# Per-pair staging of the bias columns in small SBUF tiles, and simpler ordering for the phase-move DMAs

A Trainium2 kernel in raw Bass, reviewed for correctness before it was run.

## The reference

~~~python
import numpy as np
import jax
import jax.numpy as jnp
def _softmax(x, axis=-1):
    return jax.nn.softmax(x, axis=axis)
def _gelu(x):
    return jax.nn.gelu(x, approximate=True)
def _silu(x):
    return jax.nn.silu(x)
def _sigmoid(x):
    return jax.nn.sigmoid(x)
def _layernorm(x, axis=-1, eps=1e-05):
    m = jnp.mean(x, axis=axis, keepdims=True)
    v = jnp.var(x, axis=axis, keepdims=True)
    return (x - m) / jnp.sqrt(v + eps)
def _scatter_add(tgt, idx, src, axis=0):
    return tgt.at[idx].add(src)
def _segment_sum(src, seg, n):
    return jax.ops.segment_sum(src, seg, n)
kernel_name = 'mk_cond_resid_d4_seqx_r2_d6897f'
def setup_inputs(seed: int=0):
    np.random.seed(seed)
    _w = jnp.asarray
    def _rec_inputs():
        import jax
        import jax.numpy as jnp
        _rk = jax.random.key(seed)
        x = -0.000125 + 0.9999 * jax.random.normal(jax.random.fold_in(_rk, 1), (32, 128, 2048), jnp.float32)
        _lenS = 128 - jax.random.randint(jax.random.fold_in(_rk, 7), (32,), 0, max(1, 128 // 4) + 1, jnp.int32)
        _lenS2 = 128 - jax.random.randint(jax.random.fold_in(_rk, 8), (32,), 0, max(1, 128 // 4) + 1, jnp.int32)
        cond_128 = 0.0061147 + 1.02565 * jax.random.normal(jax.random.fold_in(_rk, 11), (32, 128), jnp.float32)
        fside_S_0 = -0.022604 + 0.987366 * jax.random.normal(jax.random.fold_in(_rk, 12), (128,), jnp.float32)
        return (x, cond_128, fside_S_0)
    x, cond_128, fside_S_0 = _rec_inputs()
    def _L0_cond_setup():
        import jax, jax.numpy as jnp
        import numpy as np
        from jax import lax
        N, C_IN, L = (32, 128, 2048)
        C_OUT, K, GROUPS = (128, 9, 4)
        C_DIM, PAD, STRIDE = (128, 4, 1)
        key = jax.random.key(seed)
        k1, k2, k3, k4, k5 = jax.random.split(key, 5)
        x = jax.random.normal(k1, (N, C_IN, L), dtype=jnp.float32)
        c = jax.random.normal(k2, (N, C_DIM), dtype=jnp.float32)
        weight = jax.random.normal(k3, (C_OUT, C_IN // GROUPS, K), dtype=jnp.float32)
        c_weight = jax.random.normal(k4, (C_OUT, C_DIM), dtype=jnp.float32)
        bias = jax.random.normal(k5, (C_OUT,), dtype=jnp.float32)
        return {'x': x, 'c': c, 'weight': weight, 'c_weight': c_weight, 'bias': bias}
    _L0_cond_all = _L0_cond_setup()
    _L0_cond_in = {k: v for k, v in _L0_cond_all.items() if k in ('weight', 'c_weight')}
    del _L0_cond_all
    def _L1_cond_setup():
        import jax, jax.numpy as jnp
        import numpy as np
        K = 8
        T = 1.0
        D_EMBD = 128
        IN_C = 128
        OUT_C = 128
        BS = 32
        H = 2048
        HID = 128
        key = jax.random.key(seed)
        ks = jax.random.split(key, 10)
        s = lambda fan_in: 1.0 / np.sqrt(fan_in)
        return {'x': jax.random.normal(ks[0], (BS, IN_C, H), dtype=jnp.float32), 'embedding': jax.random.normal(ks[1], (BS, D_EMBD), dtype=jnp.float32), 'W0': jax.random.normal(ks[2], (D_EMBD, HID), dtype=jnp.float32) * s(D_EMBD), 'b0': jnp.zeros((HID,), dtype=jnp.float32), 'W1': jax.random.normal(ks[3], (HID, HID), dtype=jnp.float32) * s(HID), 'b1': jnp.zeros((HID,), dtype=jnp.float32), 'W2': jax.random.normal(ks[4], (HID, K), dtype=jnp.float32) * s(HID), 'b2': jnp.zeros((K,), dtype=jnp.float32), 'weight': jax.random.normal(ks[5], (K, OUT_C, IN_C, 1), dtype=jnp.float32) * s(IN_C), 'bias_k': jax.random.normal(ks[6], (K, OUT_C), dtype=jnp.float32) * 0.1}
    _L1_cond_all = _L1_cond_setup()
    _L1_cond_in = {k: v for k, v in _L1_cond_all.items() if k in ('W0', 'b0', 'W1', 'b1', 'W2', 'b2', 'weight', 'bias_k')}
    del _L1_cond_all
    def _L2_cond_setup():
        import jax, jax.numpy as jnp
        import numpy as np
        from jax import lax
        N, C_IN, L = (32, 128, 2048)
        C_OUT, K, GROUPS = (128, 9, 4)
        C_DIM, PAD, STRIDE = (128, 4, 1)
        key = jax.random.key(seed)
        k1, k2, k3, k4, k5 = jax.random.split(key, 5)
        x = jax.random.normal(k1, (N, C_IN, L), dtype=jnp.float32)
        c = jax.random.normal(k2, (N, C_DIM), dtype=jnp.float32)
        weight = jax.random.normal(k3, (C_OUT, C_IN // GROUPS, K), dtype=jnp.float32)
        c_weight = jax.random.normal(k4, (C_OUT, C_DIM), dtype=jnp.float32)
        bias = jax.random.normal(k5, (C_OUT,), dtype=jnp.float32)
        return {'x': x, 'c': c, 'weight': weight, 'c_weight': c_weight, 'bias': bias}
    _L2_cond_all = _L2_cond_setup()
    _L2_cond_in = {k: v for k, v in _L2_cond_all.items() if k in ('weight', 'c_weight')}
    del _L2_cond_all
    def _L3_cond_setup():
        import jax, jax.numpy as jnp
        import numpy as np
        K = 8
        T = 1.0
        D_EMBD = 128
        IN_C = 128
        OUT_C = 128
        BS = 32
        H = 2048
        HID = 128
        key = jax.random.key(seed)
        ks = jax.random.split(key, 10)
        s = lambda fan_in: 1.0 / np.sqrt(fan_in)
        return {'x': jax.random.normal(ks[0], (BS, IN_C, H), dtype=jnp.float32), 'embedding': jax.random.normal(ks[1], (BS, D_EMBD), dtype=jnp.float32), 'W0': jax.random.normal(ks[2], (D_EMBD, HID), dtype=jnp.float32) * s(D_EMBD), 'b0': jnp.zeros((HID,), dtype=jnp.float32), 'W1': jax.random.normal(ks[3], (HID, HID), dtype=jnp.float32) * s(HID), 'b1': jnp.zeros((HID,), dtype=jnp.float32), 'W2': jax.random.normal(ks[4], (HID, K), dtype=jnp.float32) * s(HID), 'b2': jnp.zeros((K,), dtype=jnp.float32), 'weight': jax.random.normal(ks[5], (K, OUT_C, IN_C, 1), dtype=jnp.float32) * s(IN_C), 'bias_k': jax.random.normal(ks[6], (K, OUT_C), dtype=jnp.float32) * 0.1}
    _L3_cond_all = _L3_cond_setup()
    _L3_cond_in = {k: v for k, v in _L3_cond_all.items() if k in ('W0', 'b0', 'W1', 'b1', 'W2', 'b2', 'weight', 'bias_k')}
    del _L3_cond_all
    return {'x': x, 'cond_128': cond_128, 'fside_S_0': fside_S_0, 'L0_cond_weight': _L0_cond_in['weight'], 'L0_cond_c_weight': _L0_cond_in['c_weight'], 'L1_cond_W0': _L1_cond_in['W0'], 'L1_cond_b0': _L1_cond_in['b0'], 'L1_cond_W1': _L1_cond_in['W1'], 'L1_cond_b1': _L1_cond_in['b1'], 'L1_cond_W2': _L1_cond_in['W2'], 'L1_cond_b2': _L1_cond_in['b2'], 'L1_cond_weight': _L1_cond_in['weight'], 'L1_cond_bias_k': _L1_cond_in['bias_k'], 'L2_cond_weight': _L2_cond_in['weight'], 'L2_cond_c_weight': _L2_cond_in['c_weight'], 'L3_cond_W0': _L3_cond_in['W0'], 'L3_cond_b0': _L3_cond_in['b0'], 'L3_cond_W1': _L3_cond_in['W1'], 'L3_cond_b1': _L3_cond_in['b1'], 'L3_cond_W2': _L3_cond_in['W2'], 'L3_cond_b2': _L3_cond_in['b2'], 'L3_cond_weight': _L3_cond_in['weight'], 'L3_cond_bias_k': _L3_cond_in['bias_k']}
def reference(x, cond_128, fside_S_0, L0_cond_weight, L0_cond_c_weight, L1_cond_W0, L1_cond_b0, L1_cond_W1, L1_cond_b1, L1_cond_W2, L1_cond_b2, L1_cond_weight, L1_cond_bias_k, L2_cond_weight, L2_cond_c_weight, L3_cond_W0, L3_cond_b0, L3_cond_W1, L3_cond_b1, L3_cond_W2, L3_cond_b2, L3_cond_weight, L3_cond_bias_k):
    import jax
    import jax.numpy as jnp
    def _L0_cond_ref(x, c, weight, c_weight, bias):
        import jax, jax.numpy as jnp
        import numpy as np
        from jax import lax
        N, C_IN, L = (32, 128, 2048)
        C_OUT, K, GROUPS = (128, 9, 4)
        C_DIM, PAD, STRIDE = (128, 4, 1)
        out = lax.conv_general_dilated(x, weight, window_strides=(STRIDE,), padding=[(PAD, PAD)], dimension_numbers=('NCH', 'OIH', 'NCH'), feature_group_count=GROUPS)
        ctx = jnp.einsum('nd,od->no', c, c_weight)
        out = out + ctx[:, :, None] + bias[None, :, None]
        return out
    def _L1_cond_ref(x, embedding, W0, b0, W1, b1, W2, b2, weight, bias_k):
        import jax, jax.numpy as jnp
        import numpy as np
        K = 8
        T = 1.0
        D_EMBD = 128
        IN_C = 128
        OUT_C = 128
        BS = 32
        H = 2048
        HID = 128
        h = jax.nn.gelu(embedding @ W0 + b0, approximate=False)
        h = jax.nn.gelu(h @ W1 + b1, approximate=False)
        att = jax.nn.softmax((h @ W2 + b2) / T, axis=-1)
        agg_w = jnp.einsum('bk,koi->boi', att, weight[..., 0])
        agg_b = att @ bias_k
        out = jnp.einsum('boi,bih->boh', agg_w, x) + agg_b[:, :, None]
        return out
    def _L2_cond_ref(x, c, weight, c_weight, bias):
        import jax, jax.numpy as jnp
        import numpy as np
        from jax import lax
        N, C_IN, L = (32, 128, 2048)
        C_OUT, K, GROUPS = (128, 9, 4)
        C_DIM, PAD, STRIDE = (128, 4, 1)
        out = lax.conv_general_dilated(x, weight, window_strides=(STRIDE,), padding=[(PAD, PAD)], dimension_numbers=('NCH', 'OIH', 'NCH'), feature_group_count=GROUPS)
        ctx = jnp.einsum('nd,od->no', c, c_weight)
        out = out + ctx[:, :, None] + bias[None, :, None]
        return out
    def _L3_cond_ref(x, embedding, W0, b0, W1, b1, W2, b2, weight, bias_k):
        import jax, jax.numpy as jnp
        import numpy as np
        K = 8
        T = 1.0
        D_EMBD = 128
        IN_C = 128
        OUT_C = 128
        BS = 32
        H = 2048
        HID = 128
        h = jax.nn.gelu(embedding @ W0 + b0, approximate=False)
        h = jax.nn.gelu(h @ W1 + b1, approximate=False)
        att = jax.nn.softmax((h @ W2 + b2) / T, axis=-1)
        agg_w = jnp.einsum('bk,koi->boi', att, weight[..., 0])
        agg_b = att @ bias_k
        out = jnp.einsum('boi,bih->boh', agg_w, x) + agg_b[:, :, None]
        return out
    x = x + _L0_cond_ref(x, cond_128, L0_cond_weight, L0_cond_c_weight, fside_S_0)
    x = x + _L1_cond_ref(x, cond_128, L1_cond_W0, L1_cond_b0, L1_cond_W1, L1_cond_b1, L1_cond_W2, L1_cond_b2, L1_cond_weight, L1_cond_bias_k)
    x = x + _L2_cond_ref(x, cond_128, L2_cond_weight, L2_cond_c_weight, fside_S_0)
    x = x + _L3_cond_ref(x, cond_128, L3_cond_W0, L3_cond_b0, L3_cond_W1, L3_cond_b1, L3_cond_W2, L3_cond_b2, L3_cond_weight, L3_cond_bias_k)
    return x
_drawn_inputs = setup_inputs
def setup_inputs(seed=0):
    import zlib
    import numpy as np
    out = dict(_drawn_inputs(seed))
    spreads = {'L1_cond_b0': (0.0, 0.626),
     'L1_cond_b1': (0.0, 0.441),
     'L1_cond_b2': (0.0, 0.343),
     'L3_cond_b0': (0.0, 0.551),
     'L3_cond_b1': (0.0, 0.358),
     'L3_cond_b2': (0.0, 0.283)}
    factors = {'L1_cond_bias_k': 35.962, 'L3_cond_bias_k': 64.0}
    for name, (base, spread) in spreads.items():
        noise = np.random.default_rng([zlib.crc32(name.encode()), seed]).standard_normal(out[name].shape)
        drawn = base * np.exp(spread * noise) if base else spread * noise
        out[name] = jnp.asarray(drawn.astype(out[name].dtype))
    for name, factor in factors.items():
        out[name] = (out[name] * factor).astype(out[name].dtype)
    return out
~~~

## The kernel before

This version passed the check below.

~~~python
from contextlib import ExitStack
import concourse.bass as bass
from concourse import mybir
F32 = mybir.dt.float32
ALU = mybir.AluOpType
ACT = mybir.ActivationFunctionType
AX = mybir.AxisListType
P = 128
NB = 32
L = 2048
G = 4
CG = P // G
K = 9
PH = P // CG
N = L // PH
NE = 8
REACH = 3
NS = 2
PAIRS = NB // NS
MOVES = PH * G
def build(nc, t, out):
    ctx = ExitStack()
    with ctx:
        def sb(name, shape, dt=F32):
            return ctx.enter_context(nc.sbuf_tensor(name, shape, dt))
        def sem(name):
            return ctx.enter_context(nc.semaphore(name))
        cond_t = sb("cond_t", [P, NB])
        eye = sb("eye_sb", [P, P])
        fside = sb("fside_sb", [P, 1])
        toep = [sb(f"toep{l}", [P, G, PH, REACH, CG]) for l in range(2)]
        cw_t = [sb(f"cw_t{l}", [P, P]) for l in range(2)]
        w0 = [sb(f"w0_{l}", [P, P]) for l in range(2)]
        w1 = [sb(f"w1_{l}", [P, P]) for l in range(2)]
        w2 = [sb(f"w2_{l}", [P, NE]) for l in range(2)]
        b0 = [sb(f"b0_{l}", [P, 1]) for l in range(2)]
        b1 = [sb(f"b1_{l}", [P, 1]) for l in range(2)]
        b2 = [sb(f"b2_{l}", [NB, NE]) for l in range(2)]
        experts = [sb(f"experts{l}", [P, NE, P]) for l in range(2)]
        bias_k = [sb(f"bias_k{l}", [NE, P]) for l in range(2)]
        hid = [sb(f"hid{l}", [P, 2, NB]) for l in range(2)]
        logit = [sb(f"logit{l}", [NB, NE]) for l in range(2)]
        top = [sb(f"top{l}", [NB, 1]) for l in range(2)]
        expo = [sb(f"expo{l}", [NB, NE]) for l in range(2)]
        total = [sb(f"total{l}", [NB, 1]) for l in range(2)]
        att = [sb(f"att{l}", [NB, NE]) for l in range(2)]
        att_diag = [sb(f"att_diag{l}", [NB, NB, NE]) for l in range(2)]
        att_t = [sb(f"att_t{l}", [NE, NB]) for l in range(2)]
        ones = sb("ones", [NB, P])
        att_all = [sb(f"att_all{l}", [P, NB, NE]) for l in range(2)]
        biases = sb("biases", [P, NB, 3 + G])
        x_in = [sb(f"x_in{s}", [P, L]) for s in range(NS)]
        x_ph = [sb(f"x_ph{s}", [P, PH, N]) for s in range(NS)]
        conv_in = [[sb(f"conv_in{l}_{s}", [P, G, N + 2]) for s in range(NS)] for l in range(2)]
        mix_in = [[sb(f"mix_in{l}_{s}", [P, PH, N]) for s in range(NS)] for l in range(2)]
        y_out = [sb(f"y_out{s}", [P, L]) for s in range(NS)]
        prod = [sb(f"prod{l}", [P, NE, P]) for l in range(2)]
        mat = [[sb(f"mat{l}_{s}", [P, P]) for s in range(NS)] for l in range(2)]
        banks = [ctx.enter_context(nc.psum_tensor(f"bank{i}", [P, N], F32)) for i in range(8)]
        loads = []
        loads.append((cond_t, t["cond_t"]))
        for l in range(2):
            loads += [(w0[l], t[f"w0_{l}"]), (b0[l], t[f"b0_{l}"]), (w1[l], t[f"w1_{l}"]),
                      (b1[l], t[f"b1_{l}"]), (w2[l], t[f"w2_{l}"]), (b2[l], t[f"b2_{l}"]),
                      (bias_k[l], t[f"bias_k{l}"]), (cw_t[l], t[f"cw_t{l}"])]
        loads += [(eye, t["eye"]), (fside, t["fside"])]
        for l in range(2):
            loads += [(toep[l], t[f"toep{l}"]), (experts[l], t[f"experts{l}"])]
        ALL = 16 * len(loads)
        consts = sem("consts")
        x_loaded = [sem(f"x_loaded{s}") for s in range(NS)]
        x_split = sem("x_split")
        x_moved = [sem(f"x_moved{s}") for s in range(NS)]
        conv_done = [sem(f"conv_done{l}") for l in range(2)]
        mix_done = [sem(f"mix_done{l}") for l in range(2)]
        mix_in_ready = [sem(f"mix_in_ready{l}") for l in range(2)]
        conv1_in_ready = sem("conv1_in_ready")
        y_ready = sem("y_ready")
        y_stored = [sem(f"y_stored{s}") for s in range(NS)]
        mat_ready = [sem(f"mat_ready{l}") for l in range(2)]
        pool_step = sem("pool_step")
        dve_step = sem("dve_step")
        act_step = sem("act_step")
        s_z = sem("mlp_product")
        s_h = sem("hidden_ready")
        s_att = sem("att_stage")
        s_pe = sem("setup_product")
        setup_dve = sem("setup_dve")
        def sample(i, s):
            return i * NS + s
        def bias(b, col):
            return biases[:, bass.ds(b, 1), col:col + 1].rearrange("p b c -> p (b c)")
        def each_pair(eng, body):
            with eng.Fori(0, PAIRS - 1) as i:
                body(i, False)
            body(PAIRS - 1, True)
        block = ctx.enter_context(nc.Block())
        @block.sync
        def _(sp):
            def load_x(b, s):
                sp.dma_start(x_in[s][:], t["x"][bass.ds(b, 1), :, :].rearrange("b c l -> (b c) l")
                             ).then_inc(x_loaded[s], 16)
            def move_x(i, s, earlier):
                b = sample(i, s)
                sp.wait_ge(x_split, b + 1)
                if earlier:
                    sp.wait_ge(conv_done[0], PH * (b - NS + 1))
                for p in range(PH):
                    for g in range(G):
                        sp.dma_start(conv_in[0][s][CG * p:CG * (p + 1), g, 1:N + 1],
                                     x_ph[s][CG * g:CG * (g + 1), p, :]).then_inc(x_moved[s], 16)
            for s in range(NS):
                load_x(s, s)
            for dst, src in loads:
                sp.dma_start(dst[:], src).then_inc(consts, 16)
            sp.wait_ge(setup_dve, 1)
            for s in range(NS):
                move_x(0, s, False)
            for s in range(NS):
                sp.wait_ge(x_split, s + 1)
                load_x(NS + s, s)
            def pair(i, last):
                if not last:
                    for s in range(NS):
                        move_x(i + 1, s, True)
                for s in range(NS):
                    b = sample(i, s)
                    sp.wait_ge(y_ready, PH * (b + 1))
                    sp.dma_start(out[bass.ds(b, 1), :, :].rearrange("b c l -> (b c) l"), y_out[s][:]
                                 ).then_inc(y_stored[s], 16)
            def body(i, last):
                pair(i, last)
            with sp.Fori(0, PAIRS - 2) as i:
                pair(i, False)
                for s in range(NS):
                    sp.wait_ge(x_split, sample(i + 1, s) + 1)
                    load_x(sample(i + 2, s), s)
            pair(PAIRS - 2, False)
            pair(PAIRS - 1, True)
            for s in range(NS):
                sp.wait_ge(y_stored[s], 16 * PAIRS)
        @block.gpsimd
        def _(pool):
            nc.gpsimd.memset(ones[:], 1.0).then_inc(pool_step, 1)
            pool.wait_ge(s_att, 6)
            pool.wait_ge(consts, ALL)
            STEPS = 4
            def mix_matrix(l, i, s, first):
                b = sample(i, s)
                done = (b * 2 + l) * STEPS + 1
                if not first:
                    pool.wait_ge(mix_done[l], PH * (b - NS + 1))
                weight = att_all[l][:, bass.ds(b, 1), :].rearrange("p b k -> p (b k)").unsqueeze(2).broadcast_to([P, NE, P])
                nc.gpsimd.tensor_tensor(prod[l][:], experts[l][:], weight, ALU.mult).then_inc(pool_step, 1)
                half, n = NE // 2, 1
                while half:
                    pool.wait_ge(pool_step, done + n)
                    nc.gpsimd.tensor_tensor(prod[l][:, 0:half, :], prod[l][:, 0:half, :],
                                            prod[l][:, half:2 * half, :], ALU.add).then_inc(pool_step, 1)
                    half, n = half // 2, n + 1
                pool.wait_ge(pool_step, done + n)
                nc.gpsimd.tensor_tensor(mat[l][s][:], prod[l][:, 0, :], eye[:], ALU.add
                                        ).then_inc(mat_ready[l], 1)
            for s in range(NS):
                for l in range(2):
                    mix_matrix(l, 0, s, True)
            with pool.Fori(1, PAIRS) as i:
                for s in range(NS):
                    for l in range(2):
                        mix_matrix(l, i, s, False)
        @block.scalar
        def _(act):
            def split_x(i, s, earlier):
                b = sample(i, s)
                act.wait_ge(x_loaded[s], 16 * (i + 1))
                if earlier:
                    act.wait_ge(x_moved[s], 16 * MOVES * i)
                nc.scalar.activation(x_ph[s][:], x_in[s][:].rearrange("c (n p) -> c p n", p=PH),
                                     ACT.Copy).then_inc(x_split, 1)
            for s in range(NS):
                split_x(0, s, False)
            act.wait_ge(consts, ALL)
            for l in range(2):
                act.wait_ge(s_z, l + 1)
                nc.scalar.activation(hid[l][:, 0, :], banks[l][:, 0:NB], ACT.Gelu, bias=b0[l][:]).then_inc(s_h, 1)
            for l in range(2):
                act.wait_ge(s_z, l + 3)
                nc.scalar.activation(hid[l][:, 1, :], banks[l][:, NB:2 * NB], ACT.Gelu, bias=b1[l][:]).then_inc(s_h, 1)
            for l in range(2):
                act.wait_ge(s_att, l + 1)
                nc.scalar.activation(expo[l][:], logit[l][:], ACT.Exp, accum_out=total[l][:]).then_inc(act_step, 1)
            def body(i, last):
                for l in range(2):
                    for s in range(NS):
                        b = sample(i, s)
                        for q in range(PH):
                            act.wait_ge(conv_done[l], PH * b + q + 1)
                            nc.scalar.activation(mix_in[l][s][:, q, :], banks[PH * s + q][:], ACT.Identity,
                                                 bias=bias(b, 0 if l == 0 else 1 + G)).then_inc(mix_in_ready[l], 1)
                    if l == 0 and not last:
                        for s in range(NS):
                            split_x(i + 1, s, True)
            act.wait_ge(setup_dve, 2)
            each_pair(act, body)
        @block.vector
        def _(dve):
            count = [0]
            def step(ins):
                count[0] += 1
                ins.then_inc(dve_step, 1)
                dve.wait_ge(dve_step, count[0])
            for l in range(2):
                for s in range(NS):
                    nc.vector.memset(conv_in[l][s][:, :, 0:1], 0.0)
                    last = nc.vector.memset(conv_in[l][s][:, :, N + 1:N + 2], 0.0)
            last.then_inc(setup_dve, 1)
            dve.wait_ge(consts, ALL)
            for l in range(2):
                for g in range(G):
                    own = toep[l][:, g, :, 1, :]
                    step(nc.vector.tensor_tensor(own, own, eye[:].rearrange("p (q i) -> p q i", q=PH), ALU.add))
            for l in range(2):
                dve.wait_ge(s_z, l + 5)
                step(nc.vector.tensor_tensor(logit[l][:], banks[l][0:NB, 128:128 + NE], b2[l][:], ALU.add))
                step(nc.vector.tensor_reduce(top[l][:], logit[l][:], AX.X, ALU.max))
                nc.vector.tensor_scalar(logit[l][:], logit[l][:], top[l][:], None, ALU.subtract).then_inc(s_att, 1)
            for l in range(2):
                dve.wait_ge(act_step, l + 1)
                step(nc.vector.reciprocal(total[l][:], total[l][:]))
                step(nc.vector.tensor_scalar(att[l][:], expo[l][:], total[l][:], None, ALU.mult))
                nc.vector.tensor_tensor(att_diag[l][:], eye[0:NB, 0:NB].unsqueeze(2).broadcast_to([NB, NB, NE]),
                                        att[l][:].unsqueeze(1).broadcast_to([NB, NB, NE]), ALU.mult).then_inc(s_att, 1)
            for l in range(2):
                dve.wait_ge(s_pe, l + 1)
                nc.vector.tensor_copy(att_t[l][:], banks[2 + l][0:NE, 0:NB])
                nc.vector.tensor_copy(att_all[l][:], banks[4 + l][:, 0:NB * NE].rearrange("p (b k) -> p b k", k=NE)
                                      ).then_inc(s_att, 1)
            dve.wait_ge(s_pe, 3)
            for l, col in ((0, 0), (1, 1 + G)):
                nc.vector.tensor_scalar(biases[:, :, col], banks[6][:, NB * l:NB * (l + 1)], fside[:], None, ALU.add)
            dve.wait_ge(s_pe, 4)
            nc.vector.tensor_copy(biases[:, :, 1:1 + G],
                                  banks[7][:, 0:G * NB].rearrange("p (g b) -> p b g", g=G))
            nc.vector.tensor_copy(biases[:, :, 2 + G], banks[7][:, G * NB:(G + 1) * NB]).then_inc(setup_dve, 1)
            dve.wait_ge(setup_dve, 2)
            def body(i, last):
                for s in range(NS):
                    b = sample(i, s)
                    for h in range(G):
                        dve.wait_ge(mix_done[0], G * b + h + 1)
                        nc.vector.tensor_scalar(conv_in[1][s][:, h, 1:N + 1], banks[PH * s + h][:],
                                                bias(b, 1 + h), None, ALU.add).then_inc(conv1_in_ready, 1)
                for s in range(NS):
                    b = sample(i, s)
                    dve.wait_ge(y_stored[s], 16 * i) if not isinstance(i, int) or i else None
                    for q in range(PH):
                        dve.wait_ge(mix_done[1], PH * b + q + 1)
                        nc.vector.tensor_scalar(y_out[s][:].rearrange("c (n p) -> c p n", p=PH)[:, q, :],
                                                banks[PH * s + q][:], bias(b, 2 + G), None, ALU.add
                                                ).then_inc(y_ready, 1)
            body(0, False)
            with dve.Fori(1, PAIRS) as i:
                body(i, False)
        @block.tensor
        def _(pe):
            pe.wait_ge(consts, ALL)
            for l in range(2):
                nc.tensor.matmul(banks[l][:, 0:NB], w0[l][:], cond_t[:], start=True, stop=True).then_inc(s_z, 1)
            for l in range(2):
                pe.wait_ge(s_h, l + 1)
                nc.tensor.matmul(banks[l][:, NB:2 * NB], w1[l][:], hid[l][:, 0, :], start=True, stop=True).then_inc(s_z, 1)
            for l in range(2):
                pe.wait_ge(s_h, l + 3)
                nc.tensor.matmul(banks[l][0:NB, 128:128 + NE], hid[l][:, 1, :], w2[l][:], start=True, stop=True).then_inc(s_z, 1)
            pe.wait_ge(pool_step, 1)
            for l in range(2):
                pe.wait_ge(s_att, l + 3)
                nc.tensor.matmul(banks[2 + l][0:NE, 0:NB], att[l][:], eye[0:NB, 0:NB], start=True, stop=True)
                nc.tensor.matmul(banks[4 + l][:, 0:NB * NE], ones[:], att_diag[l][:].rearrange("p b k -> p (b k)"),
                                 start=True, stop=True).then_inc(s_pe, 1)
            for l in range(2):
                last = nc.tensor.matmul(banks[6][:, NB * l:NB * (l + 1)], cw_t[l][:], cond_t[:], start=True, stop=True)
            last.then_inc(s_pe, 1)
            pe.wait_ge(s_att, 6)
            for h in range(G):
                for p in range(PH):
                    nc.tensor.matmul(banks[7][CG * p:CG * (p + 1), NB * h:NB * (h + 1)],
                                     bias_k[0][:, CG * h:CG * (h + 1)], att_t[0][:], start=True, stop=True,
                                     tile_position=(0, CG * p))
            nc.tensor.matmul(banks[7][:, G * NB:(G + 1) * NB], bias_k[1][:], att_t[1][:], start=True, stop=True
                             ).then_inc(s_pe, 1)
            pe.wait_ge(setup_dve, 2)
            def conv(l, i, s, earlier):
                b = sample(i, s)
                if l == 0:
                    pe.wait_ge(x_moved[s], 16 * MOVES * (i + 1))
                else:
                    pe.wait_ge(conv1_in_ready, G * (b + 1))
                for q in range(PH):
                    bank = banks[PH * s + q]
                    if l == 0 and earlier:
                        pe.wait_ge(y_ready, PH * (b - NS) + q + 1)
                    for m in range(REACH):
                        for g in range(G):
                            last = nc.tensor.matmul(bank[CG * g:CG * (g + 1), :], toep[l][:, g, q, m, :],
                                                    conv_in[l][s][:, g, m:m + N], start=m == 0, stop=m == REACH - 1,
                                                    tile_position=(0, CG * g))
                    last.then_inc(conv_done[l], 1)
            def mix(l, i, s):
                b = sample(i, s)
                pe.wait_ge(mat_ready[l], b + 1)
                pe.wait_ge(mix_in_ready[l], PH * (b + 1))
                for h in range(G):
                    bank = banks[PH * s + h]
                    if l == 0:
                        for p in range(PH):
                            last = nc.tensor.matmul(bank[CG * p:CG * (p + 1), :], mat[0][s][:, CG * h:CG * (h + 1)],
                                                    mix_in[0][s][:, p, :], start=True, stop=True,
                                                    tile_position=(0, CG * p))
                    else:
                        last = nc.tensor.matmul(bank[:], mat[1][s][:], mix_in[1][s][:, h, :], start=True, stop=True)
                    last.then_inc(mix_done[l], 1)
            def body(i, earlier):
                for l in range(2):
                    for s in range(NS):
                        conv(l, i, s, earlier)
                    for s in range(NS):
                        mix(l, i, s)
            body(0, False)
            with pe.Fori(1, PAIRS) as i:
                body(i, True)
def toeplitz(w):
    import numpy as np
    t = np.zeros((PH, CG, G, PH, REACH, CG), w.dtype)
    by_group = w.reshape(G, CG, CG, K)
    for p in range(PH):
        for q in range(PH):
            for m in range(REACH):
                tap = PH * (m - 1) + p - q + K // 2
                if 0 <= tap < K:
                    t[p, :, :, q, m, :] = by_group[:, :, :, tap].transpose(2, 0, 1)
    return t.reshape(P, G, PH, REACH, CG)
def kernel(**inputs):
    import numpy as np
    import concourse.bacc as bacc
    from concourse.bass_utils import run_bass_kernel_spmd
    a = {k: np.asarray(v) for k, v in inputs.items()}
    lay = {"x": a["x"], "cond_t": a["cond_128"].T, "fside": a["fside_S_0"].reshape(P, 1),
           "eye": np.eye(P, dtype=np.float32)}
    for l in range(2):
        conv, mix = f"L{2 * l}_cond_", f"L{2 * l + 1}_cond_"
        lay[f"toep{l}"] = toeplitz(a[conv + "weight"])
        lay[f"cw_t{l}"] = a[conv + "c_weight"].T
        lay[f"w0_{l}"], lay[f"w1_{l}"], lay[f"w2_{l}"] = a[mix + "W0"], a[mix + "W1"], a[mix + "W2"]
        lay[f"b0_{l}"], lay[f"b1_{l}"] = a[mix + "b0"].reshape(P, 1), a[mix + "b1"].reshape(P, 1)
        lay[f"b2_{l}"] = np.broadcast_to(a[mix + "b2"], (NB, NE))
        lay[f"experts{l}"] = a[mix + "weight"][..., 0].transpose(2, 0, 1)
        lay[f"bias_k{l}"] = a[mix + "bias_k"]
    lay = {k: np.ascontiguousarray(v) for k, v in lay.items()}
    nc = bacc.Bacc("TRN2", target_bir_lowering=False, num_devices=1)
    t = {k: nc.dram_tensor(f"in_{k}", v.shape, mybir.dt.from_np(v.dtype), kind="ExternalInput").ap()
         for k, v in lay.items()}
    out = nc.dram_tensor("out", (NB, P, L), F32, kind="ExternalOutput").ap()
    build(nc, t, out)
    r = run_bass_kernel_spmd(nc, [{f"in_{k}": v for k, v in lay.items()}], core_ids=[0])
    return r.results[0]["out"]
~~~

## The change

The bias operands of the main loop were read straight from `biases` at a register-held sample offset on every ScalarE and VectorE instruction. VectorE now copies the seven columns of each sample of the pair once into a fixed tile `bias_now[s]`, announces it on `bias_ready`, and both engines read bias columns at static addresses. The SP queue also drops its own wait on `conv_done[0]` before moving a new sample into `conv_in[0]`, since the `x_split` wait is meant to carry that ordering already.

~~~diff
--- before.py
+++ after.py
@@ -48,8 +48,9 @@
         att_t = [sb(f"att_t{l}", [NE, NB]) for l in range(2)]
         ones = sb("ones", [NB, P])
         att_all = [sb(f"att_all{l}", [P, NB, NE]) for l in range(2)]
         biases = sb("biases", [P, NB, 3 + G])
+        bias_now = [sb(f"bias_now{s}", [P, 3 + G]) for s in range(NS)]
         x_in = [sb(f"x_in{s}", [P, L]) for s in range(NS)]
         x_ph = [sb(f"x_ph{s}", [P, PH, N]) for s in range(NS)]
         conv_in = [[sb(f"conv_in{l}_{s}", [P, G, N + 2]) for s in range(NS)] for l in range(2)]
         mix_in = [[sb(f"mix_in{l}_{s}", [P, PH, N]) for s in range(NS)] for l in range(2)]
@@ -85,12 +86,13 @@
         s_h = sem("hidden_ready")
         s_att = sem("att_stage")
         s_pe = sem("setup_product")
         setup_dve = sem("setup_dve")
+        bias_ready = sem("bias_ready")
         def sample(i, s):
             return i * NS + s
-        def bias(b, col):
-            return biases[:, bass.ds(b, 1), col:col + 1].rearrange("p b c -> p (b c)")
+        def bias(s, col):
+            return bias_now[s][:, col:col + 1]
         def each_pair(eng, body):
             with eng.Fori(0, PAIRS - 1) as i:
                 body(i, False)
             body(PAIRS - 1, True)
@@ -99,13 +101,10 @@
         def _(sp):
             def load_x(b, s):
                 sp.dma_start(x_in[s][:], t["x"][bass.ds(b, 1), :, :].rearrange("b c l -> (b c) l")
                              ).then_inc(x_loaded[s], 16)
-            def move_x(i, s, earlier):
-                b = sample(i, s)
-                sp.wait_ge(x_split, b + 1)
-                if earlier:
-                    sp.wait_ge(conv_done[0], PH * (b - NS + 1))
+            def move_x(i, s):
+                sp.wait_ge(x_split, sample(i, s) + 1)
                 for p in range(PH):
                     for g in range(G):
                         sp.dma_start(conv_in[0][s][CG * p:CG * (p + 1), g, 1:N + 1],
                                      x_ph[s][CG * g:CG * (g + 1), p, :]).then_inc(x_moved[s], 16)
@@ -114,16 +113,16 @@
             for dst, src in loads:
                 sp.dma_start(dst[:], src).then_inc(consts, 16)
             sp.wait_ge(setup_dve, 1)
             for s in range(NS):
-                move_x(0, s, False)
+                move_x(0, s)
             for s in range(NS):
                 sp.wait_ge(x_split, s + 1)
                 load_x(NS + s, s)
             def pair(i, last):
                 if not last:
                     for s in range(NS):
-                        move_x(i + 1, s, True)
+                        move_x(i + 1, s)
                 for s in range(NS):
                     b = sample(i, s)
                     sp.wait_ge(y_ready, PH * (b + 1))
                     sp.dma_start(out[bass.ds(b, 1), :, :].rearrange("b c l -> (b c) l"), y_out[s][:]
@@ -189,15 +188,16 @@
             for l in range(2):
                 act.wait_ge(s_att, l + 1)
                 nc.scalar.activation(expo[l][:], logit[l][:], ACT.Exp, accum_out=total[l][:]).then_inc(act_step, 1)
             def body(i, last):
+                act.wait_ge(bias_ready, sample(i, NS))
                 for l in range(2):
                     for s in range(NS):
                         b = sample(i, s)
                         for q in range(PH):
                             act.wait_ge(conv_done[l], PH * b + q + 1)
                             nc.scalar.activation(mix_in[l][s][:, q, :], banks[PH * s + q][:], ACT.Identity,
-                                                 bias=bias(b, 0 if l == 0 else 1 + G)).then_inc(mix_in_ready[l], 1)
+                                                 bias=bias(s, 0 if l == 0 else 1 + G)).then_inc(mix_in_ready[l], 1)
                     if l == 0 and not last:
                         for s in range(NS):
                             split_x(i + 1, s, True)
             act.wait_ge(setup_dve, 2)
@@ -244,20 +244,24 @@
             nc.vector.tensor_copy(biases[:, :, 2 + G], banks[7][:, G * NB:(G + 1) * NB]).then_inc(setup_dve, 1)
             dve.wait_ge(setup_dve, 2)
             def body(i, last):
                 for s in range(NS):
+                    nc.vector.tensor_copy(bias_now[s][:], biases[:, bass.ds(sample(i, s), 1), :].rearrange(
+                        "p b c -> p (b c)")).then_inc(bias_ready, 1)
+                dve.wait_ge(bias_ready, sample(i, NS))
+                for s in range(NS):
                     b = sample(i, s)
                     for h in range(G):
                         dve.wait_ge(mix_done[0], G * b + h + 1)
                         nc.vector.tensor_scalar(conv_in[1][s][:, h, 1:N + 1], banks[PH * s + h][:],
-                                                bias(b, 1 + h), None, ALU.add).then_inc(conv1_in_ready, 1)
+                                                bias(s, 1 + h), None, ALU.add).then_inc(conv1_in_ready, 1)
                 for s in range(NS):
                     b = sample(i, s)
                     dve.wait_ge(y_stored[s], 16 * i) if not isinstance(i, int) or i else None
                     for q in range(PH):
                         dve.wait_ge(mix_done[1], PH * b + q + 1)
                         nc.vector.tensor_scalar(y_out[s][:].rearrange("c (n p) -> c p n", p=PH)[:, q, :],
-                                                banks[PH * s + q][:], bias(b, 2 + G), None, ALU.add
+                                                banks[PH * s + q][:], bias(s, 2 + G), None, ALU.add
                                                 ).then_inc(y_ready, 1)
             body(0, False)
             with dve.Fori(1, PAIRS) as i:
                 body(i, False)
~~~

## The check

The check is the build for the chip, then a run in the instruction-level simulator with its race detector on. The run must end, and the outputs must be finite and agree with the reference within bounds. The ways it can end:

A. it passes
B. a data race: two accesses to the same memory (SBUF, PSUM or DRAM) that nothing orders, a PSUM bank conflict among them
C. a semaphore race: a wait that different increments can meet, or an increment or clear that is not ordered with a wait and can change what the wait sees
D. deadlock or hang: instructions wait on each other for ever, whether the build finds the cycle, the simulator stops, or the run times out
E. NaN or inf turns up in an output or on the way
F. wrong values: finite, but they differ from the reference by more than the check allows
G. a read of memory that was never written or still holds another tile's data, or an access out of bounds
H. the build refuses the kernel: no space, an operand or instruction that the hardware rules do not allow, or a check of the builder such as low-precision accumulation
I. the chip stops the program with an error

## The review, before the run

**Removed wait in `move_x`.** The DMAs overwrite `conv_in[0][s]`, which PE read in pair i.
- SP now waits only for `x_split >= sample(i + 1, s) + 1`.
- That count needs ScalarE's `split_x(i + 1, s, True)`. It sits after the whole l = 0 loop of `body(i)`, which waits `conv_done[l], PH * b + q + 1` for both samples.
- The last such wait is 4(2i+1)+4 = 8i+8. The old SP wait asked for 4(2i+s+1), at most 8i+8.
- The chain PE → ScalarE → SP therefore covers it for both s, including s = 0, because both splits follow both samples' waits. `x_split` has one in-order producer.
- The first moves still wait for `setup_dve`. The pad columns 0 and N+1 are not in the DMA's range.

**`bias_now`, write to read.** VectorE makes two copies per trip, each incrementing `bias_ready`.
- After trip i the count is 2i+2, which equals `sample(i, NS)`.
- ScalarE waits for it at the top of each `body`, over trips 0..14 and then 15.
- VectorE waits for it before its own first use, so the same-engine read after write is closed. It runs trip 0 and then 1..15.
- Only VectorE increments it and nothing clears it.
- The copies read `biases` after `dve.wait_ge(setup_dve, 2)`, so every column is written.

**`bias_now`, reuse against ScalarE.** There is one buffer per s, overwritten at the top of trip i+1.
- ScalarE's last read of trip i is the l = 1, s = 1, q = 3 activation, which increments `mix_in_ready[1]`.
- PE's `mix(1, i, 1)` waits `PH * (b + 1)` = 8i+8 there before it produces `mix_done[1]`.
- VectorE ends trip i waiting for `mix_done[1]` up to 4(2i+1)+4 = 8i+8. All ScalarE reads of trip i, l = 0 included, finish before the overwrite.

**`bias_now`, reuse against VectorE itself.** This is the place that deserves the least trust.
- The last `tensor_scalar` of trip i reads `bias_now[1][:, 6]`. The next trip's `tensor_copy` calls write `bias_now[0]` and `bias_now[1]`, and VectorE never waits on `y_ready` in between.
- Only program order on one in-order engine separates that read from the write.
- The Trainium skill's VectorE page documents the unsafe same-engine case as read after write, where a stale scalar operand was measured. Here the hazard is a write after a read: the older instruction takes its per-partition scalar before a younger one can write.
- A detector that demanded completion for this case would object, and no line in the loop would answer it.

**Deadlock.** ScalarE's trip i now needs VectorE to have finished trip i-1.
- That needs `mix_done[1]` of pair i-1, hence ScalarE's own trip i-1, and `y_stored` for pairs up to i-2.
- SP issues those stores in `pair(i - 2)`, before it waits for the `x_split` of pair i in `pair(i - 1)`. SP can block on pair i+1's split only later. There is no cycle.
- In trip 0 VectorE copies at once after setup, before any wait on PE.

**Other WAR and PSUM.** `x_ph` is still guarded by `x_moved`, `y_out` by `y_stored`, and the banks by `mix_in_ready`, `conv1_in_ready` and `y_ready`. None of these lines changed.

**Shapes and layout.** `biases[:, bass.ds(sample(i, s), 1), :]` is [128, 1, 7] and contiguous, so `"p b c -> p (b c)"` gives [128, 7], matching `bias_now[s]`. The pool code already flattens `att_all` in this form at a register offset. Every operand starts at partition 0.

**Values.** Columns 0, 1+h, 5 and 6 keep their meaning, the copy is fp32 to fp32, and index s picks the sample of the current pair. The numerics are unchanged.

**Space.** Two tiles of 28 bytes per partition (before padding) and one semaphore are added. SBUF use is roughly 150 KiB per partition, far below the limit.

Chances: A 73%, B 18%, C 2%, D 2%, E 1%, F 1%, G 1%, H 1%, I 1%.

Forecast: A.

## The result

The version failed with a data race.

~~~text
RaceCondition: Single-core race (core 0)
WRITE(bias_now0) without proper synchronization with prior op READ(bias_now0) which is DVE instruction #50, but this WRITE is only synchronized with DVE instructions through #46.
Prior Instruction I-634 : DVE TensorScalarPtr wait:S[mix_done1]>=4 out=[dt.float32@y_out0_set+3:[[2048, 128], [4, 512]]] in=[dt.float32@bank3_set:[[512, 128], [1, 512]], dt.float32@bias_now0_set+6:[[7, 128], [1, 1]]] op0=AluOpType.add reverse0=False op1=AluOpType.bypass reverse1=False apply_transpose=False is_tensor_scalar_addr=False is_scalar_tensor_tensor=False is_tensor_tensor_scan=False negate_second_output=False  update:S[y_ready]++1
Current Instruction I-648 : DVE TensorCopy out=[dt.float32@bias_now0_set:[[7, 128], [1, 7]]] in=[dt.float32@biases_set:R[DVE_tmp_655][[224, 128], [1, 7]]]  update:S[bias_ready]++1
~~~

## The repair

A later version passed the same check. Against the failing version:

~~~diff
--- before.py
+++ after.py
@@ -149,6 +149,8 @@
                 done = (b * 2 + l) * STEPS + 1
                 if not first:
                     pool.wait_ge(mix_done[l], PH * (b - NS + 1))
+                if s or not first:
+                    pool.wait_ge(mat_ready[l], b)
                 weight = att_all[l][:, bass.ds(b, 1), :].rearrange("p b k -> p (b k)").unsqueeze(2).broadcast_to([P, NE, P])
                 nc.gpsimd.tensor_tensor(prod[l][:], experts[l][:], weight, ALU.mult).then_inc(pool_step, 1)
                 half, n = NE // 2, 1
@@ -244,6 +246,8 @@
             nc.vector.tensor_copy(biases[:, :, 2 + G], banks[7][:, G * NB:(G + 1) * NB]).then_inc(setup_dve, 1)
             dve.wait_ge(setup_dve, 2)
             def body(i, last):
+                if not isinstance(i, int):
+                    dve.wait_ge(y_ready, PH * sample(i, 0))
                 for s in range(NS):
                     nc.vector.tensor_copy(bias_now[s][:], biases[:, bass.ds(sample(i, s), 1), :].rearrange(
                         "p b c -> p (b c)")).then_inc(bias_ready, 1)
~~~

## Which parts matter

Each of these was run through the same check:

- only the part of the repair at lines 152 to 152 (from `weight = att_all[l][:, bass.ds(b, 1), :].rearrange("p b k -> p (b k)")`) of the failing version: failed with a data race, as before
- only the part of the repair at lines 247 to 247 (from `for s in range(NS):`) of the failing version: passed the check

## Why

**The lines.** The change gives VectorE a buffer that it overwrites on every trip: `nc.vector.tensor_copy(bias_now[s][:], ...)` at the top of `body`. VectorE is also the last reader of that buffer, in the `y_out` loop at the bottom of the previous trip: `banks[PH * s + q][:], bias(s, 2 + G), None, ALU.add`. Before the change the operand came from `biases`, which is written once in setup, so no such reuse existed. Nothing in the failing version makes the copy wait for those reads.

**The two accesses.** The prior read waits for `S[mix_done1]>=4`, reads `bank3` and writes `y_out0`. That is `PH * b + q + 1` with b = 0 and q = 3, in the unrolled `body(0, False)`. The write takes its source offset from a register, so it belongs to the `Fori` loop. Its prior read is still one of trip 0, so it is the s = 0 copy of the first loop trip, i = 1.

**The numbers 46 and 50.** VectorE issues 36 instructions in setup:
- 8 memsets and 8 Toeplitz adds;
- 6 for the logits and 6 for the attention;
- 4 copies of attention results;
- 4 that fill `biases`.

Trip 0 then has:
- #37 and #38, the two `bias_now` copies;
- #39 to #46, the writes of `conv_in[1]`;
- #47 to #50, `y_out[0]`;
- #51 to #54, `y_out[1]`.

So #50 is the reported read.

VectorE's last wait before the new copy is for `mix_done[1]` ≥ 8. PE raises that after `conv(1, 0, 1)`, which waited for `conv1_in_ready` ≥ 8. The eighth such increment is #46, so what VectorE can prove about itself ends there. The `y_out` instructions increment only `y_ready`, and VectorE never waits on it.

The missing order does come round, but too late. PE's next `conv(0, ...)` calls wait on `y_ready` up to 8, and VectorE sees this at its next `mix_done[0]` wait, below the copies. Moving the copies under that wait would not help: ScalarE needs `bias_ready` before it produces the `mix_in` data that `mix_done[0]` depends on, so the engines would block (not run).

**The repair.** `dve.wait_ge(y_ready, PH * sample(i, 0))` waits for 8i. Each trip gives eight `y_ready` increments, all from VectorE, so 8i means that every `y_out` instruction of trips 0 to i−1 has completed. This covers the reads of both `bias_now[0]` and `bias_now[1]`. The guard `if not isinstance(i, int)` skips trip 0, which has no earlier reader. All the awaited increments come from instructions issued before the wait, so it cannot block for ever.

This is a real order between the read and the write, not a way round the checker. The line alone passed the check.

The GpSimd wait, `pool.wait_ge(mat_ready[l], b)`, has nothing to do with this fault. Alone it left the data race, and the version before the change passed without it.

The removed `conv_done[0]` wait in `move_x` is not at fault either: it stays removed in the run that passed.

**Not settled.** The tool stopped at `bias_now0`. The reads of `bias_now1` at #51 to #54 are just as uncovered by this count, but no message shows them.

## On a chip

Harm on a chip is not shown and looks unlikely. The Trainium skill's VectorE page measures stale data for a read after a write on that engine and gives no case of one instruction's write overtaking an earlier instruction's read, while its engine queue is described in the TensorE page as strict FIFO. Here four other VectorE instructions stand between the last read of `bias_now[0]` and its overwrite, and one between those of `bias_now[1]`, so as far as the evidence goes it is the checker that objects.

## The review in hindsight

The review found the exact place and then chose another letter. It wrote that "VectorE never waits on `y_ready` in between" and that "A detector that demanded completion for this case would object, and no line in the loop would answer it". Both sentences came true, and the semaphore it named is the one the repair waits on.

The step that went wrong is "the older instruction takes its per-partition scalar before a younger one can write". That argues about the engine, while the check is the race detector. The page it leaned on documents a read after a write and does not state that a write after a read needs no wait, so the suspicion was set aside rather than closed by a line of code.

The kernel that passed gave a hint before any run. In two places where an engine overwrites what it has itself just read, it waits first: `step(...)` around the `tensor_reduce` before `logit` is rewritten, and `pool.wait_ge(pool_step, done + n)` between the in-place adds on `prod`. Both waits also close a read after a write, so the hint is not proof. The new reuse had no such wait, and counting back from `mix_done[1]` ends at `conv1_in_ready`, before the `y_out` reads.

The ScalarE half of the reuse, the `move_x` chain and the deadlock trace were sound: the run with only the `y_ready` wait added passed.

## What to carry to other kernels

When a change turns a write-once table into a small buffer refilled on every trip, list all its readers, the refilling engine included. For each one, follow the refill's waits back to an increment made by that reader's last read of the buffer or, on a compute engine, by a later compute instruction or explicit drain of that engine; for the refilling engine's own reads, an explicit drain between the read and the refill serves too. The race detector did not accept same-engine program order for this write after a read, so a wait that traces back to the engine's own completion of that read, directly or through another engine, or an explicit drain between the two, was needed here, and an existing semaphore may already supply the count.
